# A change to a kernel

A Trainium2 kernel in Tile for eight cores. Each change is traced through the code before it is run; then its result is given, and at the end why.

## The inputs

From the reference program:

~~~python
kernel_name = 'mk_conv_attn_hybrid_d2_conv_nhwc96_eedcf0'
~~~

The reference program's inputs, by name, type and shape, before any split over the cores:

~~~text
x: bfloat16 [64, 55, 55, 96]
L0_conv_raw_kernel: bfloat16 [96, 25, 25]
L0_conv_bias: bfloat16 [96]
L1_attn_w1: bfloat16 [192, 96]
L1_attn_bn1_gamma: bfloat16 [192]
L1_attn_bn1_beta: bfloat16 [192]
L1_attn_bn1_mean: bfloat16 [192]
L1_attn_bn1_var: bfloat16 [192]
L1_attn_r: bfloat16 [192, 192]
L1_attn_i: bfloat16 [192, 192]
L1_attn_rb: bfloat16 [192]
L1_attn_ib: bfloat16 [192]
L1_attn_w2: bfloat16 [96, 192]
L1_attn_bn2_gamma: bfloat16 [96]
L1_attn_bn2_beta: bfloat16 [96]
L1_attn_bn2_mean: bfloat16 [96]
L1_attn_bn2_var: bfloat16 [96]
L1_ffn_W1: bfloat16 [384, 96]
L1_ffn_b1: bfloat16 [384]
L1_ffn_W2: bfloat16 [96, 384]
L1_ffn_b2: bfloat16 [96]
~~~

## The kernel

This version passes the check below. Parts that the changes do not touch are left out, as marked.

~~~python
import numpy as np
import ml_dtypes
import concourse.bass as bass
import concourse.tile as tile
from concourse import mybir
F16 = mybir.dt.float16
F32 = mybir.dt.float32
BF = mybir.dt.bfloat16
U16 = mybir.dt.uint16
U8 = mybir.dt.uint8
A = mybir.AluOpType
AF = mybir.ActivationFunctionType
X = mybir.AxisListType.X
S = 55
C = 96
CP = 98
H = 192
NK = 28
NG = 36
NB = 8
YP = 57
TOK = 2 * YP
def input_shard_spec():
    return {"x": (("core_a", "core_b", "hbm"), None, None, None)}
def _consts():
    ind = np.zeros((81, 19, 19, 19), np.float32)
    for dy in range(9):
        for dx in range(9):
            for qo in range(19):
                qi = qo + dy - 4
                if 0 <= qi < 19:
                    ind[dy * 9 + dx, qo, dx + 5, qi] = 1.0
    n = np.arange(S)
    k1 = np.arange(NK)
    isq = 1.0 / np.sqrt(S)
    ph = 2 * np.pi * np.outer(n, k1) / S
    f = np.zeros((TOK, 2, 2, NK))
    yy = n % 3 * 19 + n // 3
    for b in range(2):
        f[b * YP + yy, 0, b] = np.cos(ph) * isq
        f[b * YP + yy, 1, b] = -np.sin(ph) * isq
    k = k1[:, None] + S * n[None, :]
    th = 2 * np.pi * ((n[:, None, None] * k[None]) % (S * S)) / (S * S)
    d = np.zeros((128, NK, 112))
    d[0:S, :, 0:S] = np.cos(th) * isq
    d[64:64 + S, :, 0:S] = np.sin(th) * isq
    d[0:S, :, 56:56 + S] = -np.sin(th) * isq
    d[64:64 + S, :, 56:56 + S] = np.cos(th) * isq
    e = np.zeros((112, NK, 110))
    tk = th.transpose(2, 1, 0)
    e[0:S, :, 0:S] = np.cos(tk) * isq * 0.5
    e[56:56 + S, :, 0:S] = -np.sin(tk) * isq * 0.5
    e[0:S, :, S:] = np.sin(tk) * isq * 0.5
    e[56:56 + S, :, S:] = np.cos(tk) * isq * 0.5
    w = np.where(k1 == 0, 1.0, 2.0)[:, None]
    fi = np.zeros((NK, 2, 2, 2, YP))
    for b in range(2):
        fi[:, b, 0, b, 0:S] = np.cos(ph.T) * w * isq
        fi[:, b, 1, b, 0:S] = -np.sin(ph.T) * w * isq
        fi[0, b, 1, b, 0:S] = 1.0
    sel = np.zeros((5, 19, 2, 3, 5, TOK))
    for b in range(2):
        for py in range(3):
            for r in range(5):
                for q in range(19):
                    sel[r, q, b, py, r, b * YP + 3 * q + py] = 1.0
    im = np.zeros((C, CP))
    im[:, :C] = np.eye(C)
# ... lines 69 to 79 stand in the diff
        "eyeb": np.eye(128).astype(ml_dtypes.bfloat16),
    }
class Ctx:
    pass
# ... lines 84 to 96 stand in the diff
def _rsqrt(nc, out, v, scale=1.0, eps=1e-5):
    nc.vector.tensor_scalar(v, v, scale, eps, A.mult, A.add)
    nc.scalar.activation(v, v, AF.Sqrt)
    nc.vector.reciprocal(out, v)
# ... lines 101 to 107 stand in the diff
    for i, nm in enumerate(("gamma", "var", "beta", "mean")):
        ld(out=pv[:, i, :], in_=ins["L1_attn_bn1_" + nm][:].rearrange("(i p) -> p i", p=96))
    s1 = wp.tile([96, 2], F32, name="s1")
    b1 = wp.tile([96, 2], F32, name="b1")
    nc.vector.tensor_copy(s1[:], pv[:, 1, :])
    _rsqrt(nc, s1[:], s1[:])
    nc.vector.tensor_tensor(s1[:], s1[:], pv[:, 0, :], A.mult)
    nc.vector.tensor_tensor(b1[:], pv[:, 3, :], s1[:], A.mult)
    nc.vector.tensor_tensor(b1[:], pv[:, 2, :], b1[:], A.subtract)
    wf = wp.tile([96, 2, C], F32, name="wf")
    wm = wp.tile([96, 2], F32, name="wm")
    wa = wp.tile([96, 2, CP], F16, name="wa")
    for i in range(2):
        nc.vector.tensor_scalar(wf[:, i, :], wl[:, i, :], s1[:, i:i + 1], None, A.mult)
    nc.vector.tensor_reduce(wm[:], wf[:], X, A.add)
    nc.vector.tensor_scalar(wm[:], wm[:], 1.0 / C, None, A.mult)
    for i in range(2):
        nc.vector.tensor_scalar(wa[:, i, 0:C], wf[:, i, :], wm[:, i:i + 1], None, A.subtract)
    nc.vector.tensor_copy(wa[:, :, C], b1[:])
    nc.vector.memset(wa[:, :, C + 1:CP], 0.0)
    k.w1T = cp.tile([128, H], F16, name="w1T")
    nc.vector.memset(k.w1T[96:128], 0.0)
    ps = k.psum.tile([128, 2, 1024], F16, name="ps", tag="ps")
    for i in range(2):
        nc.tensor.transpose(ps[0:97, 0, i * 96:i * 96 + 96], wa[:, i, 0:97], cs["eye"][0:96, 0:96])
    nc.scalar.copy(k.w1T[0:97], ps[0:97, 0, 0:H])
    w2l = wp.tile([96, H], BF, name="w2l")
    ld(out=w2l[:], in_=ins["L1_attn_w2"][:, :])
    qv = wp.tile([96, 4], BF, name="qv")
    for i, nm in enumerate(("gamma", "var", "beta", "mean")):
        ld(out=qv[:, i:i + 1], in_=ins["L1_attn_bn2_" + nm][:].unsqueeze(1))
    s2 = wp.tile([96, 1], F32, name="s2")
    b2 = wp.tile([96, 1], F32, name="b2")
    nc.vector.tensor_copy(s2[:], qv[:, 1:2])
    _rsqrt(nc, s2[:], s2[:])
    nc.vector.tensor_tensor(s2[:], s2[:], qv[:, 0:1], A.mult)
    nc.vector.tensor_tensor(b2[:], qv[:, 3:4], s2[:], A.mult)
    nc.vector.tensor_tensor(b2[:], qv[:, 2:3], b2[:], A.subtract)
    w2d = wp.tile([96, 384], F16, name="w2d")
    nc.vector.memset(w2d[:], 0.0)
    nc.vector.tensor_scalar(w2d[:, 0:H], w2l[:], s2[:], None, A.mult)
    nc.vector.tensor_copy(w2d[:, 320:384], w2d[:, 128:H])
    b2h = wp.tile([96, 1], F16, name="b2h")
    nc.vector.tensor_copy(b2h[:], b2[:])
    ps2 = k.psum.tile([128, 2, 512], F32, name="ps", tag="ps")
    for i in range(3):
        nc.tensor.matmul(ps2[:, 0, i * CP:(i + 1) * CP], lhsT=w2d[:, i * 128:(i + 1) * 128], rhs=cs["im"][:],
                         start=True, stop=True)
    nc.tensor.matmul(ps2[0:CP, 1, 0:1], lhsT=cs["im"][:], rhs=b2h[:], start=True, stop=True)
    k.w2T = cp.tile([128, 3 * CP], F16, name="w2T")
    flat = ps2[:, 0, 0:3 * CP]
    nc.scalar.activation(k.w2T[:], flat, AF.Copy)
    k.b2c = cp.tile([CP, 1], F32, name="b2c")
    nc.vector.tensor_copy(k.b2c[:], ps2[0:CP, 1, 0:1])
    k.one = cp.tile([CP, S], F16, name="one")
    nc.vector.memset(k.one[:], 1.0)
    k.ones = cp.tile([128, 128], F16, name="ones")
    nc.vector.memset(k.ones[:], 1.0)
    prm = wp.tile([128, 2, 4], BF, name="prm")
    for i, nm in enumerate(("r", "i")):
        t = ins["L1_attn_" + nm]
        ld(out=prm[:, 0, i:i + 1], in_=bass.AP(t, 0, [[H + 1, 128], [1, 1]]))
        for q in range(2):
            ld(out=prm[q * 64:q * 64 + 64, 1, i:i + 1], in_=bass.AP(t, 128 * (H + 1), [[H + 1, 64], [1, 1]]))
    for i, nm in enumerate(("rb", "ib")):
        t = ins["L1_attn_" + nm]
        ld(out=prm[:, 0, 2 + i:3 + i], in_=t[0:128].unsqueeze(1))
        for q in range(2):
            ld(out=prm[q * 64:q * 64 + 64, 1, 2 + i:3 + i], in_=t[128:192].unsqueeze(1))
    k.prm = cp.tile([128, 2, 4], F32, name="prmf")
    nc.vector.tensor_copy(k.prm[:], prm[:])
    fl = wp.tile([128, 3, C + 1], BF, name="fl")
    ld(out=fl[:, :, 0:C], in_=ins["L1_ffn_W1"][:, :].rearrange("(i p) c -> p i c", p=128))
    ld(out=fl[:, :, C:C + 1], in_=ins["L1_ffn_b1"][:].rearrange("(i p o) -> p i o", p=128, o=1))
    fh = wp.tile([128, 3, C + 1], F16, name="fh")
    fq = wp.tile([128, 3, C + 1], F16, name="fq")
    nc.vector.tensor_copy(fh[:], fl[:])
    _quant(nc.vector, fq[:], fh[:])
    gl = wp.tile([96, 384], BF, name="gl")
    ld(out=gl[:], in_=ins["L1_ffn_W2"][:, :])
    gh = wp.tile([96, 384], F16, name="gh")
    gq = wp.tile([96, 384], F16, name="gq")
    nc.vector.tensor_copy(gh[:], gl[:])
    _quant(nc.vector, gq[:], gh[:])
    ps3 = k.psum.tile([128, 2, 1024], F16, name="ps", tag="ps")
    for i in range(3):
        nc.tensor.transpose(ps3[0:97, 0, i * 128:(i + 1) * 128], fq[:, i, :], cs["eye"][:])
        nc.tensor.transpose(ps3[:, 1, i * C:(i + 1) * C], gq[:, i * 128:(i + 1) * 128], cs["eye"][0:96, 0:96])
    k.f1T = cp.tile([128, 384], F16, name="f1T")
    nc.vector.memset(k.f1T[96:128], 0.0)
    k.f2T = cp.tile([128, 3, C], F16, name="f2T")
    nc.scalar.copy(k.f1T[0:97], ps3[0:97, 0, 0:384])
    nc.scalar.copy(k.f2T[:], ps3[:, 1, 0:3 * C].rearrange("p (a b) -> p a b", a=3))
    hl = wp.tile([1, C], BF, name="hl")
    ld(out=hl[:], in_=ins["L1_ffn_b2"][:].unsqueeze(0))
    hh = wp.tile([1, C], F16, name="hh")
    k.fb2 = cp.tile([128, 4, C], F16, name="fb2")
    nc.vector.memset(k.fb2[:], 0.0)
    nc.vector.tensor_copy(hh[:], hl[:])
    for i in range(4):
        _quant(nc.vector, k.fb2[0:1, i, :], hh[:])
def _evac(k, out, in_, n, relu=False):
    nc = k.nc
    ca, cv = 0.84 * n + 60, 1.05 * n + 70
    if k.la + ca <= k.lv + cv:
        k.la += ca
        if relu:
            nc.scalar.activation(out, in_, AF.Relu)
        else:
            nc.scalar.copy(out, in_)
    else:
        k.lv += cv
        if relu:
            nc.vector.tensor_scalar(out, in_, 0.0, None, A.max)
        else:
# ... lines 223 to 396 stand in the diff
        sd = k.sp.tile([128, 3, 14, 2, 56], F16, name="sd", bufs=1)
        for i in range(3):
            ab = k.sp.tile([128, 14, 112], F16, name="ab")
            for q0 in (0, 8):
                n = 8 if q0 == 0 else 6
                ps = k.psum.tile([128, 2, 512], F32, name="ps", tag="ps")
                hn2 = n // 2
                for q in range(n):
                    k1 = half * 14 + q0 + q
# ... lines 406 to 415 stand in the diff
                yield
            pc = 0 if i < 2 else 1
            rd, idg, rb, ib = (k.prm[:, pc, j:j + 1] for j in range(4))
            a_, b_ = ab[:, :, 0:56], ab[:, :, 56:112]
            W = 14 * 56
            tsef = k.sp.tile([128, 5, 14, 56], F16, name="tsef")
            nc.vector.tensor_scalar(tsef[:, 0], a_, rd, rb, A.mult, A.add)
            nc.scalar.activation(tsef[:, 1], b_, AF.Abs, scale=idg)
            nc.vector.tensor_scalar(tsef[:, 2], a_, idg, ib, A.mult, A.add)
            nc.vector.tensor_scalar(tsef[:, 3], b_, rd, None, A.mult)
            t, s, e, f, p = (tsef[:, j].rearrange("p a b -> p (a b)") for j in range(5))
            k.la += 840
            k.lv += 4000
            yield
            nc.vector.tensor_tensor(p, e, f, A.add)
            nc.vector.tensor_tensor(f, e, f, A.subtract)
            nc.vector.tensor_tensor(s, t, s, A.max)
            nc.vector.tensor_tensor(s, t, s, A.add)
            nc.vector.tensor_scalar(tsef[:, 3:5].rearrange("p a b c -> p (a b c)"),
                                    tsef[:, 3:5].rearrange("p a b c -> p (a b c)"), 0.0, None, A.max)
            nc.vector.tensor_scalar(sd[:, i, :, 0, :], tsef[:, 1], 0.0, None, A.max)
            nc.vector.tensor_tensor(sd[:, i, :, 1, :], tsef[:, 4], tsef[:, 3], A.subtract)
            yield
        for q0 in range(half * 14, half * 14 + 14, 4):
            nq = min(4, half * 14 + 14 - q0)
            ps = k.psum.tile([128, 2, 512], F32, name="ps", tag="ps")
            for q in range(nq):
                kk = q0 + q - half * 14
                o = ps[0:112, q // 2, q % 2 * 2 * CP:(q % 2 + 1) * 2 * CP]
                nc.tensor.matmul(o, lhsT=sd[:, 2, kk].rearrange("p s w -> p (s w)"), rhs=k.w2T[:, CP:3 * CP],
                                 start=True, stop=False)
                for b in range(2):
                    nc.tensor.matmul(o[:, b * CP:(b + 1) * CP], lhsT=sd[:, b, kk].rearrange("p s w -> p (s w)"),
                                     rhs=k.w2T[:, 0:CP], start=False, stop=(b == 1))
            if nq == 4:
                _evac(k, Yp[:, 2 * q0:2 * q0 + 8, :].rearrange("p (a n) c -> p a (n c)", a=2), ps[0:112, :, 0:4 * CP], 8 * CP)
# ... lines 452 to 476 stand in the diff
            nc.vector.tensor_copy(Ct[:, x0 + a:x0 + a + m, :].rearrange("p x c -> p (x c)"), ps[0:112, a // 10, 0:m * CP])
            k.lv += 0.53 * m * CP + 70
        yield
NCH = 7
class Chunk:
    pass
def _tail_stages(k, emit):
    nc, cs, tp = k.nc, k.cs, k.tp
    def load(ch):
        ch.tl = k.tl[ch.g % len(k.tl)]
        for b in range(2):
            nc.sync.dma_start(out=ch.tl[b * YP:b * YP + S, 0:ch.n, :], in_=k.tD[2 * ch.pr + b, :, ch.x0:ch.x0 + ch.n, :])
    def inv(ch):
        n, x0 = ch.n, ch.x0
        ps = k.psum.tile([128, 2, 512], F32, name="pt", tag="pt")
        ch.t2 = t2 = tp.tile([TOK, 8, CP], F16, name="t2", bufs=10)
        for a in range(0, n, 4):
            m = min(4, n - a)
            o = ps[0:TOK, a // 4, 0:m * CP]
            nc.tensor.matmul(o, lhsT=cs["fi"][:], rhs=k.Ct[ch.pr][:, x0 + a:x0 + a + m, :].rearrange("p x c -> p (x c)"),
                             start=True, stop=False)
            ov = o.rearrange("p (x c) -> p x c", c=CP)
            nc.tensor.matmul(ov[:, :, C], lhsT=cs["eye"][0:TOK, 0:TOK], rhs=k.mt[:, ch.pr, x0 + a:x0 + a + m],
                             start=False, stop=False)
            nc.tensor.matmul(ov[:, :, 0:C], lhsT=cs["eye"][0:TOK, 0:TOK], rhs=ch.tl[:, a:a + m, :],
                             start=False, stop=True)
        if n == 8:
            _evac(k, t2[:].rearrange("p (a x) c -> p a (x c)", a=2), ps[0:TOK, :, 0:4 * CP], 8 * CP)
        else:
            for a in range(0, n, 4):
                m = min(4, n - a)
                _evac(k, t2[:, a:a + m, :].rearrange("p x c -> p (x c)"), ps[0:TOK, a // 4, 0:m * CP], m * CP)
    def cen(ch):
        n = ch.n
        ch.xc = tp.tile([TOK, 8, C], F16, name="xc", bufs=3)
        nc.gpsimd.tensor_tensor(ch.xc[:, 0:n], ch.t2[:, 0:n, 0:C], ch.t2[:, 0:n, C:C + 1].broadcast_to([TOK, n, C]), A.subtract)
        ch.sq = tp.tile([TOK, 8, C], BF, name="sq2")
        nc.gpsimd.tensor_tensor(ch.sq[:, 0:n], ch.xc[:, 0:n], ch.xc[:, 0:n], A.mult)
    def var(ch):
        n = ch.n
        ch.v = tp.tile([TOK, 8], F32, name="v", bufs=3)
        nc.vector.tensor_reduce(ch.v[:, 0:n], ch.sq[:, 0:n], X, A.add)
        nc.vector.tensor_scalar(ch.v[:, 0:n], ch.v[:, 0:n], 1.0 / C, 1e-5, A.mult, A.add)
        nc.scalar.activation(ch.v[:, 0:n], ch.v[:, 0:n], AF.Sqrt)
        k.lv += 1100
        k.la += 60
    def nrm(ch):
        n = ch.n
        nc.vector.reciprocal(ch.v[:, 0:n], ch.v[:, 0:n])
        ch.xn = tp.tile([TOK, 8, C], F16, name="xn")
        nc.gpsimd.tensor_tensor(ch.xn[:, 0:n], ch.xc[:, 0:n], ch.v[:, 0:n].unsqueeze(2).broadcast_to([TOK, n, C]), A.mult)
    def qx(ch):
        n = ch.n
        _quant(nc.vector, ch.xn[:, 0:n], ch.xn[:, 0:n])
        ch.xT = k.xT[ch.g % 2]
        ps = k.psum.tile([128, 2, 1024], F16, name="pt", tag="pt")
        for i in range(n):
            nc.tensor.transpose(ps[0:C, 0, i * TOK:(i + 1) * TOK], ch.xn[:, i, :], cs["eye"][0:TOK, 0:TOK])
        nc.vector.tensor_copy(ch.xT[0:C, 0:n, :].rearrange("p x t -> p (x t)"), ps[0:C, 0, 0:n * TOK])
        k.lv += 900
    def f1(ch, blk):
        n = ch.n
        if blk == 0:
            ch.hq = tp.tile([128, 3, 8 * TOK], F16, name="hq", bufs=2)
        hid = ch.hq
        ps = k.psum.tile([128, 2, 512], F32, name="pt", tag="pt")
# ... lines 543 to 546 left out
        if n == 8:
            _evac(k, hid[:, blk, :].rearrange("p (a t) -> p a t", a=2), ps[:, :, 0:4 * TOK], 8 * TOK, relu=True)
        else:
            for a in range(0, n, 4):
                m = min(4, n - a)
                _evac(k, hid[:, blk, a * TOK:(a + m) * TOK], ps[:, a // 4, 0:m * TOK], m * TOK, relu=True)
    def qh(ch):
        n = ch.n
        _quant(nc.vector, ch.hq[:, :, 0:n * TOK], ch.hq[:, :, 0:n * TOK])
        k.lv += 800
    def f2(ch):
        n = ch.n
        ps = k.psum.tile([128, 2, 512], F32, name="pt", tag="pt")
        ch.y = y = tp.tile([TOK, 8, C], F16, name="y")
# ... lines 561 to 569 left out
        if n == 8:
            _evac(k, y[:].rearrange("p (a x) c -> p a (x c)", a=2), ps[0:TOK, :, 0:4 * C], 8 * C)
        else:
            for a in range(0, n, 4):
                m = min(4, n - a)
                _evac(k, y[:, a:a + m, :].rearrange("p x c -> p (x c)"), ps[0:TOK, a // 4, 0:m * C], m * C)
    def fin(ch):
        n = ch.n
        ot = tp.tile([TOK, 8, C], BF, name="ot", bufs=2)
        nc.gpsimd.tensor_tensor(ot[:, 0:n], ch.y[:, 0:n], ch.t2[:, 0:n, 0:C], A.add)
        emit(ch.pr, ot, ch.x0, n)
    return [(load, 0), (inv, 2), (cen, 3), (var, 4), (nrm, 5), (qx, 6), (lambda c: f1(c, 0), 7), (lambda c: f1(c, 1), 7),
            (lambda c: f1(c, 2), 7), (qh, 8), (f2, 9), (fin, 10)]
def _pipeline(k, emit):
    npair = NB // 2
    res = []
    k.Ct = res
    stages = _tail_stages(k, emit)
    last = max(d for _, d in stages)
    chunks = []
    for pr in range(npair):
        for ci in range(NCH):
            ch = Chunk()
            ch.pr, ch.x0, ch.n, ch.g = pr, ci * 8, min(8, S - ci * 8), len(chunks)
            chunks.append(ch)
    _load_tn(k, 0)
    NS = 14 + 12 + 2 * (3 * 4 + 4) + 7 + 3
    spec = iter(())
    done = 0
    def advance(upto):
        nonlocal done
        while done < upto:
            if next(spec, "end") == "end":
                done = 10 ** 9
                return
            done += 1
    calls = len(stages)
    for step in range(len(chunks) + last):
        if step < 2:
            if step == 0:
                spec = _spectral(k, 0, res)
                advance(10 ** 8)
        t = step - 2
        if 0 <= t < len(chunks) and t % NCH == 0:
            advance(10 ** 8)
            pr = t // NCH + 1
            spec = _spectral(k, pr, res) if pr < npair else iter(())
            done = 0
        si = 0
        for fn, dly in sorted(stages, key=lambda s: -s[1]):
            c = step - dly
            si += 1
            if 0 <= c < len(chunks):
                fn(chunks[c])
            if t >= 0:
                advance(((t % NCH) * calls + si) * NS / (NCH * calls))
    advance(10 ** 8)
def _compute(tc, ins, emit):
    k = Ctx()
    nc = tc.nc
    k.nc, k.tc, k.la, k.lv = nc, tc, 0, 0
    k.late_loads = []
    k.tD = nc.dram_tensor("t_spill", [NB, S, S, C], F16)
    k.tDv = k.tD[:, :, :, :].rearrange("b y x c -> b y (x c)")
    k.tnD = nc.dram_tensor("tn_spill", [NB // 2, C, 60 * TOK], F16)
# ... lines 635 to 653 stand in the diff
                nc.gpsimd.memset(k.tl[i][:], 0.0)
            for i in range(2):
                nc.gpsimd.memset(k.xT[i][96:128], 0.0)
                nc.vector.memset(k.xT[i][96:97], 1.0)
            _pipeline(k, emit)
def kernel(tc, ins, outs):
    from concourse.kernels.custom_comms.mesh import tile_mesh_allgather_device
    nc = tc.nc
    out = outs[0][:, :, :, :].rearrange("(r p b) y x c -> p r b (y x c)", r=8, b=2)
    mine = [nc.dram_tensor("mine%d" % i, [2, S * S * C], BF) for i in range(4)]
    every = [nc.dram_tensor("every%d" % i, [8, 2, S * S * C], BF) for i in range(4)]
    def emit(pr, ot, x0, n):
        for b in range(2):
            nc.sync.dma_start(out=mine[pr][b].rearrange("(y x c) -> y x c", y=S, x=S)[:, x0:x0 + n, :],
                              in_=ot[b * YP:b * YP + S, 0:n])
        if x0 + n == S:
            tile_mesh_allgather_device(tc, every[pr][:], mine[pr][:], replica_groups=[list(range(8))])
            nc.sync.dma_start(out=out[pr], in_=every[pr][:])
    _compute(tc, ins, emit)
~~~

## The check

Each version is built for the chip and then run in the instruction-level simulator with its race detector on. The run must end, and the outputs must be finite and agree with the reference within bounds. A version can fail by a data race, a semaphore race, a deadlock, NaN or inf, wrong values, a read of memory that it has not written, or a refusal by the build. The simulator fills memory that was never written with NaN and refuses most reads of bytes that still belong to an earlier tile. Tile gives a tile its slot at its first write; tiles of one tag take their slots in the order in which the code first writes them, while other ready work may be reordered; a deadlock over slots is found when the kernel is built.

## Change 1, to the kernel above

~~~diff
--- before.py
+++ after.py
@@ -69,11 +69,12 @@
     im[:, C] = 1.0 / C
     h = np.float16
     return {
-        "ind": ind.reshape(81, -1).astype(ml_dtypes.bfloat16),
+        "ind": np.pad(ind.reshape(81, -1), ((0, 15), (0, 0))).astype(ml_dtypes.bfloat16),
+        "perm": np.eye(95).reshape(5, 19, 5, 19).transpose(0, 1, 3, 2).reshape(95, 95).astype(h),
         "f": f.reshape(TOK, -1).astype(h),
         "d": d.reshape(128, -1).astype(h),
         "e": e.reshape(112, -1).astype(h),
-        "sel": sel.reshape(95, -1).astype(h),
+        "sel": np.pad(sel.reshape(95, -1), ((0, 0), (0, 14))).astype(h),
         "fi": fi.reshape(112, TOK).astype(h),
         "im": im.astype(h),
         "eye": np.eye(128).astype(h),
@@ -84,13 +85,19 @@
 def _load_consts(k):
     nc, cp = k.nc, k.cpool
     k.cs = {}
-    for name, arr in _consts().items():
+    k.cd = _consts()
+    for name, arr in k.cd.items():
+        if name == "ind":
+            continue
         dt = F16 if arr.dtype == np.float16 else BF
         dr = nc.inline_tensor(arr, "cst_" + name)
-        t = (k.wpool if name in ("ind", "sel") else cp).tile(list(arr.shape), dt, name="c_" + name)
-        eng = nc.sync if name in ("ind", "eyeb") else nc.gpsimd
-        k.late_loads.append((eng, t, dr)) if name not in ("ind", "eyeb") else eng.dma_start(out=t[:], in_=dr[:, :])
+        t = (k.wpool if name in ("sel", "perm") else cp).tile(list(arr.shape), dt, name="c_" + name)
+        if name in ("eye", "eyeb"):
+            nc.sync.dma_start(out=t[:], in_=dr[:, :])
+        else:
+            k.late_loads.append((t, dr))
         k.cs[name] = t
+KI = 128
 MAGIC = 1.5 * 2.0 ** 31
 def _quant(eng, out16, in16):
     eng.tensor_scalar(out16.bitcast(U16), in16.bitcast(U16), MAGIC, MAGIC, A.add, A.subtract)
@@ -101,7 +108,9 @@
 def _prep_weights(k, ins):
     nc, cp, wp = k.nc, k.cpool, k.wpool
     cs = k.cs
-    ld = nc.gpsimd.dma_start
+    for t, dr in k.late_loads:
+        nc.scalar.dma_start(out=t[:], in_=dr[:, :])
+    ld = nc.scalar.dma_start
     wl = wp.tile([96, 2, C], BF, name="wl")
     ld(out=wl[:], in_=ins["L1_attn_w1"][:, :].rearrange("(i p) c -> p i c", p=96))
     pv = wp.tile([96, 4, 2], BF, name="pv")
@@ -223,174 +232,213 @@
             nc.vector.tensor_copy(out, in_)
 def _conv_phase(k, ins):
     nc, cs, tc = k.nc, k.cs, k.tc
+    HB = NB // 2
+    GH = HB * NG
     with tc.tile_pool(name="conv", bufs=1) as vp:
-        G = NB * NG
         kl = vp.tile([C, 625], BF, name="kl")
         nc.scalar.dma_start(out=kl[:], in_=ins["L0_conv_raw_kernel"][:, :, :].rearrange("c a b -> c (a b)"))
-        xu = vp.tile([95, G, C], BF, name="xu")
+        ind = vp.tile([128, 6860], BF, name="ind")
+        ir = nc.inline_tensor(k.cd["ind"], "cst_ind")
+        for i, eng in enumerate((nc.sync, nc.scalar, nc.sync)):
+            eng.dma_start(out=ind[0:96, i * 2287:min(6859, (i + 1) * 2287)], in_=ir[:, i * 2287:min(6859, (i + 1) * 2287)])
+        Tf = vp.tile([128, 3 * C * 95], BF, name="T")
+        T = Tf[:].rearrange("p (d c m) -> p d c m", d=3, c=C)
+        xu = vp.tile([128, 2 * GH, C], BF, name="xu")
+        zr = nc.inline_tensor(np.zeros((1, 3 * C * 95 + 288), ml_dtypes.bfloat16), "cst_zero")
         x = ins["x"]
-        xj = xu[:].rearrange("p (b j x) c -> p b j (x c)", j=4, x=3)
-        nc.vector.memset(xj[:, :, 3, :], 0.0)
-        zd = nc.inline_tensor(np.zeros((5, NB, 24 * C), ml_dtypes.bfloat16), "cst_zero")
-        nc.gpsimd.dma_start(out=xu[18::19].rearrange("p (b g) c -> p b (g c)", g=NG)[:, :, 12 * C:], in_=zd[:, :, :])
-        for j, r, py in [(j, r, py) for j in range(4) for r in range(5 if j < 3 else 3) for py in range(3)]:
+        kT = vp.tile([128, C], BF, name="kT")
+        nc.vector.memset(kT[64:128], 0.0)
+        nc.gpsimd.memset(ind[96:128, :].bitcast(F32), 0.0)
+        nc.gpsimd.memset(xu[96:128, 0:GH].bitcast(F32), 0.0)
+        nc.vector.memset(xu[96:128, GH:].bitcast(F32), 0.0)
+        def zero(dst, np_, *dims):
+            nc.scalar.dma_start(out=dst, in_=bass.AP(zr, 0, [[0, np_]] + [list(d) for d in dims]))
+        zero(Tf[95:96, :], 1, (1, 3 * C * 95))
+        zero(xu[95:96].rearrange("p g c -> p (g c)"), 1, (1, 2 * GH * C))
+        zero(xu[18:95:19].rearrange("p (b g) c -> p b (g c)", g=NG)[:, :, 12 * C:], 5, (0, NB), (1, 24 * C))
+        xg = xu[:].rearrange("p (g j t) c -> p g j (t c)", j=4, t=3)
+        zero(xg[57:76, :, 3, C:], 19, (0, 3 * NB), (1, 2 * C))
+        zero(xg[76:95, :, 3, :], 19, (0, 3 * NB), (1, 3 * C))
+        for n, (j, r, py) in enumerate([(j, r, py) for j in range(4) for r in range(5 if j < 3 else 4) for py in range(3)]):
             nq = 19 if py == 0 else 18
-            src = bass.AP(x, (py * S + 15 * j + 3 * r) * C, [[3 * S * C, nq], [S * S * C, NB], [1, 3 * C]])
+            w = 3 * C if (j, r) != (3, 3) else C
+            src = bass.AP(x, (py * S + 15 * j + 3 * r) * C, [[3 * S * C, nq], [S * S * C, NB], [1, w]])
             dst = xu[r * 19:r * 19 + nq].rearrange("q (b g) c -> q b (g c)", g=NG)
             g0 = (py * 12 + j * 3) * C
-            (nc.sync, nc.scalar)[(py + r) % 2].dma_start(out=dst[:, :, g0:g0 + 3 * C], in_=src)
-        for py in range(3):
-            nq = 19 if py == 0 else 18
-            src = bass.AP(x, (py * S + 54) * C, [[3 * S * C, nq], [S * S * C, NB], [1, C]])
-            dst = xu[57:57 + nq].rearrange("q (b g) c -> q b (g c)", g=NG)
-            nc.sync.dma_start(out=dst[:, :, (py * 12 + 9) * C:(py * 12 + 10) * C], in_=src)
+            (nc.gpsimd if n % 4 == 3 else nc.sync).dma_start(out=dst[:, :, g0:g0 + w], in_=src)
         kt = vp.tile([C, 9, 9], BF, name="kt")
-        nc.vector.tensor_copy(kt[:], kl[:].rearrange("c (a b) -> c a b", a=25)[:, 0::3, 0::3])
-        nc.vector.memset(kt[:, 4, 4:5], 0.0)
+        nc.scalar.copy(kt[:], kl[:].rearrange("c (a b) -> c a b", a=25)[:, 0::3, 0::3])
+        nc.scalar.mul(kt[:, 4, 4:5], kt[:, 4, 4:5], 0.0)
         kps = k.psum.tile([128, 2, 1024], BF, name="ps", tag="ps")
         nc.tensor.transpose(kps[0:81, 0, 0:C], kt[:].rearrange("c a b -> c (a b)"), cs["eyeb"][0:C, 0:C])
-        kT = vp.tile([81, C], BF, name="kT")
-        nc.vector.tensor_copy(kT[:], kps[0:81, 0, 0:C])
+        nc.scalar.copy(kT[0:81], kps[0:81, 0, 0:C])
         cb = vp.tile([95, C], BF, name="cb")
         nc.scalar.dma_start(out=cb[:], in_=ins["L0_conv_bias"][:].partition_broadcast(95))
         cbh = vp.tile([95, C], F16, name="cbh")
         nc.vector.tensor_copy(cbh[:], cb[:])
-        T = vp.tile([95, 3, C, 95], BF, name="T")
-        iv = cs["ind"][:].rearrange("t (o w) -> t o w", o=19)
+        nc.gpsimd.memset(T[0:95, 2, :, 0:19], 0.0)
+        nc.vector.memset(Tf[96:128, :].bitcast(F32), 0.0)
+        k.lv += 13000
+        iv = ind[:, 0:6859].rearrange("t (o w) -> t o w", o=19)
         for d in range(3):
-            for m0 in range(0, 95, 10):
-                n = min(10, 95 - m0)
+            ms = range(0, 95) if d == 1 else range(0, 76) if d == 0 else range(19, 95)
+            for m0 in range(ms[0], ms[-1] + 1, 10):
+                n = min(10, ms[-1] + 1 - m0)
                 tp = k.psum.tile([128, 2, 512], F32, name="ps", tag="ps")
                 for m in range(m0, m0 + n):
                     r0, q0 = m // 19, m % 19
                     R0 = 5 * (d - 1) - r0 + 9
                     nc.tensor.matmul(tp[0:95, (m - m0) // 5, (m - m0) % 5 * C:((m - m0) % 5 + 1) * C],
-                                     lhsT=iv[:, q0, R0 * 19:R0 * 19 + 95], rhs=kT[:], start=True, stop=True)
+                                     lhsT=iv[0:KI, q0, R0 * 19:R0 * 19 + 95], rhs=kT[0:KI], start=True, stop=True)
                 if n == 10:
                     src = tp[0:95, :, 0:480].rearrange("p a (m c) -> p a m c", c=C)
-                    dst = T[:, d, :, m0:m0 + n].rearrange("p c (a m) -> p a m c", a=2)
+                    dst = T[0:95, d, :, m0:m0 + n].rearrange("p c (a m) -> p a m c", a=2)
+                    _evac(k, dst, src, 96 * n)
                 else:
-                    src = tp[0:95, 0, 0:480].rearrange("p (m c) -> p m c", c=C)
-                    dst = T[:, d, :, m0:m0 + n].rearrange("p c m -> p m c")
-                _evac(k, dst, src, 96 * n)
-        u = xu[:].bitcast(F16)
-        st = k.psum.tile([128, 2, 512], F32, name="ps", tag="ps")
-        xv = xu[:].rearrange("p (b j) c -> p b j c", j=12)
-        CH = 6
-        sq = None
-        for c0 in range(0, C, 2):
-            cp_ = k.psum.tile([128, 2, 512], F32, name="ps", tag="ps")
-            for i in range(2):
-                c = c0 + i
-                o = cp_[0:95, i, 0:G]
-                ov = o.rearrange("p (b j) -> p b j", j=12)
-                nc.tensor.matmul(o, lhsT=T[:, 1, c, :], rhs=xu[:, :, c], start=True, stop=False)
-                nc.tensor.matmul(ov[:, :, 3:12], lhsT=T[:, 0, c, :], rhs=xv[:, :, 0:9, c], start=False, stop=False)
-                nc.tensor.matmul(ov[:, :, 0:9], lhsT=T[:, 2, c, :], rhs=xv[:, :, 3:12, c], start=False, stop=True)
-            nc.vector.scalar_tensor_tensor(
-                u[:, :, c0:c0 + 2].rearrange("p g c -> p c g"), cp_[0:95, :, 0:G], 1.0,
-                xu[:, :, c0:c0 + 2].rearrange("p g c -> p c g"), A.add, A.mult)
-            if (c0 + 2) % CH == 0:
-                a = c0 + 2 - CH
-                nc.vector.tensor_tensor(u[:, :, a:a + CH], u[:, :, a:a + CH],
-                                        cbh[:, a:a + CH].unsqueeze(1).broadcast_to([95, G, CH]), A.add)
-                sq = k.vpool2.tile([95, CH, G], BF, name="sq")
-                nc.scalar.activation(sq[:], u[:, :, a:a + CH].rearrange("p g c -> p c g"), AF.Square)
-                for c in range(a, a + CH):
-                    nc.tensor.matmul(st[0:95, 0, 0:G], lhsT=cs["eye"][0:95, 0:95], rhs=u[:, :, c],
+                    for a in range(0, n, 5):
+                        e = min(5, n - a)
+                        _evac(k, T[0:95, d, :, m0 + a:m0 + a + e].rearrange("p c m -> p m c"),
+                              tp[0:95, a // 5, 0:e * C].rearrange("p (m c) -> p m c", c=C), 96 * e)
+        uf = xu[:].bitcast(F16)
+        mean = vp.tile([95, GH], F32, name="mean")
+        var = vp.tile([95, GH], F32, name="var")
+        m2 = vp.tile([95, GH], F32, name="m2")
+        rs = vp.tile([95, GH], F16, name="rs")
+        mh = vp.tile([95, GH], F16, name="mh")
+        sts = {}
+        def conv(hf):
+            xs = xu[:, hf * GH:(hf + 1) * GH, :]
+            u = uf[:, hf * GH:(hf + 1) * GH, :]
+            xv = xs.rearrange("p (b j) c -> p b j c", j=12)
+            st = sts[hf] = k.psum.tile([128, 2, 512], F32, name="st", tag="st", bufs=1)
+            def stats(sq, a):
+                for c in range(a, a + 6):
+                    nc.tensor.matmul(st[0:95, 0, 0:GH], lhsT=cs["eye"][:, 0:95], rhs=u[:, :, c],
                                      start=(c == 0), stop=(c == C - 1))
-                    nc.tensor.matmul(st[0:95, 1, 0:G], lhsT=cs["eyeb"][0:95, 0:95], rhs=sq[:, c - a, :],
+                    nc.tensor.matmul(st[0:95, 1, 0:GH], lhsT=cs["eyeb"][:, 0:95], rhs=sq[:, c - a, :],
                                      start=(c == 0), stop=(c == C - 1))
-        mean = vp.tile([95, G], F32, name="mean")
-        var = vp.tile([95, G], F32, name="var")
-        m2 = vp.tile([95, G], F32, name="m2")
-        rs = vp.tile([95, G], F16, name="rs")
-        nc.vector.tensor_scalar(mean[:], st[0:95, 0, 0:G], 1.0 / C, None, A.mult)
-        nc.vector.tensor_tensor(m2[:], mean[:], mean[:], A.mult)
-        nc.vector.scalar_tensor_tensor(var[:], st[0:95, 1, 0:G], 1.0 / C, m2[:], A.mult, A.subtract)
-        nc.vector.tensor_scalar(var[:], var[:], 0.0, None, A.max)
-        with nc.allow_low_precision("unit-scale factor"):
-            _rsqrt(nc, rs[:], var[:])
-        mh = vp.tile([95, G], F16, name="mh")
-        nc.vector.tensor_copy(mh[:], mean[:])
-        sv = cs["sel"][:].rearrange("p (b y r t) -> p b y r t", b=2, y=3, r=5)
-        mps = k.psum.tile([128, 2, 512], F32, name="ps", tag="ps")
-        for pr in range(NB // 2):
-            for r in range(5):
-                for b in range(2):
-                    for py in range(3):
-                        g0 = (2 * pr + b) * NG + py * 12
-                        nc.tensor.matmul(mps[0:TOK, 0, (pr * 5 + r) * 12:(pr * 5 + r + 1) * 12],
-                                         lhsT=sv[:, b, py, r, :], rhs=mh[:, g0:g0 + 12],
-                                         start=(b == 0 and py == 0), stop=(b == 1 and py == 2))
-            nc.vector.tensor_copy(k.mt[:, pr].rearrange("p (j r x) -> p j r x", r=5, x=3),
-                                  mps[0:TOK, 0, pr * 60:(pr + 1) * 60].rearrange("p (r j x) -> p j r x", r=5, x=3))
-        for j, r, py in [(j, r, py) for j in range(4) for r in range(5 if j < 3 else 3) for py in range(3)]:
-            nq = 19 if py == 0 else 18
-            dst = bass.AP(k.tD, (py * S + 15 * j + 3 * r) * C, [[3 * S * C, nq], [S * S * C, NB], [1, 3 * C]])
-            src = u[r * 19:r * 19 + nq].rearrange("q (b g) c -> q b (g c)", g=NG)
-            g0 = (py * 12 + j * 3) * C
-            nc.sync.dma_start(out=dst, in_=src[:, :, g0:g0 + 3 * C])
-        for py in range(3):
-            nq = 19 if py == 0 else 18
-            dst = bass.AP(k.tD, (py * S + 54) * C, [[3 * S * C, nq], [S * S * C, NB], [1, C]])
-            src = u[57:57 + nq].rearrange("q (b g) c -> q b (g c)", g=NG)
-            nc.sync.dma_start(out=dst, in_=src[:, :, (py * 12 + 9) * C:(py * 12 + 10) * C])
-        for b in range(NB):
-            gs = slice(b * NG, (b + 1) * NG)
-            tn = k.vpool2.tile([95, NG, C], F16, name="tn")
-            (nc.gpsimd if b % 4 == 3 else nc.vector).tensor_tensor(
-                tn[:], u[:, gs, :], rs[:, gs].unsqueeze(2).broadcast_to([95, NG, C]), A.mult)
-            if b % 2 == 0:
-                tt = k.vpool2.tile([C, 12, 5, 2, 3, 19], F16, name="tt")
-            for hf in range(2):
-                tp = k.psum.tile([128, 2, 1024], F16, name="ps", tag="ps")
-                for i in range(18):
-                    jp, py = hf * 6 + i // 3, i % 3
-                    nc.tensor.transpose(tp[0:C, i // 9, i % 9 * 96:i % 9 * 96 + 95], tn[:, py * 12 + jp, :],
-                                        cs["eye"][0:95, 0:95])
-                for a in range(2):
-                    j0 = hf * 6 + a * 3
-                    for py in range(3):
-                        _evac(k, tt[:, j0:j0 + 3, :, b % 2, py, :],
-                              tp[0:C, a, 0:864].rearrange("p (j y t) -> p j y t", y=3, t=96)[:, :, py, 0:95]
-                              .rearrange("p j (r q) -> p j r q", r=5), 285)
-            if b % 2 == 1:
-                nc.scalar.dma_start(out=k.tnD[b // 2], in_=tt[:].rearrange("p j r b y q -> p (j r b y q)"))
+            prev = None
+            for c0 in range(0, C, 6):
+                cp_ = k.psum.tile([128, 2, 512], F32, name="ps", tag="ps")
+                for i in range(6):
+                    c = c0 + i
+                    o = cp_[0:95, i // 3, i % 3 * GH:(i % 3 + 1) * GH]
+                    ov = o.rearrange("p (b j) -> p b j", j=12)
+                    nc.tensor.matmul(o, lhsT=T[:, 1, c, :], rhs=xs[:, :, c], start=True, stop=False)
+                    nc.tensor.matmul(ov[0:76, :, 3:12], lhsT=T[:, 0, c, 0:76], rhs=xv[:, :, 0:9, c], start=False, stop=False)
+                    nc.tensor.matmul(ov[:, :, 0:9], lhsT=T[:, 2, c, :], rhs=xv[:, :, 3:12, c], start=False, stop=True)
+                if prev is not None:
+                    stats(*prev)
+                ub = u[0:95, :, c0:c0 + 6]
+                nc.vector.scalar_tensor_tensor(
+                    ub.rearrange("p g (a c) -> p a c g", a=2), cp_[0:95, :, 0:3 * GH].rearrange("p a (c g) -> p a c g", c=3),
+                    1.0, xs[0:95, :, c0:c0 + 6].rearrange("p g (a c) -> p a c g", a=2), A.add, A.mult)
+                nc.vector.tensor_tensor(ub, ub, cbh[:, c0:c0 + 6].unsqueeze(1).broadcast_to([95, GH, 6]), A.add)
+                sq = k.vpool2.tile([128, 6, GH], BF, name="sq")
+                nc.scalar.activation(sq[:], u[:, :, c0:c0 + 6].rearrange("p g c -> p c g"), AF.Square)
+                k.lv += 1500
+                k.la += 800
+                prev = (sq, c0)
+                yield
+            stats(*prev)
+        def spill():
+            for n, (j, r, py) in enumerate([(j, r, py) for j in range(4) for r in range(5 if j < 3 else 4) for py in range(3)]):
+                nq = 19 if py == 0 else 18
+                w = 3 * C if (j, r) != (3, 3) else C
+                dst = bass.AP(k.tD, (py * S + 15 * j + 3 * r) * C, [[3 * S * C, nq], [S * S * C, NB], [1, w]])
+                src = uf[r * 19:r * 19 + nq].rearrange("q (b g) c -> q b (g c)", g=NG)
+                g0 = (py * 12 + j * 3) * C
+                nc.sync.dma_start(out=dst, in_=src[:, :, g0:g0 + w])
+        def post(hf):
+            st = sts[hf]
+            u = uf[:, hf * GH:(hf + 1) * GH, :]
+            nc.vector.tensor_scalar(mean[:], st[0:95, 0, 0:GH], 1.0 / C, None, A.mult)
+            nc.vector.tensor_tensor(m2[:], mean[:], mean[:], A.mult)
+            nc.vector.scalar_tensor_tensor(var[:], st[0:95, 1, 0:GH], 1.0 / C, m2[:], A.mult, A.subtract)
+            nc.vector.tensor_scalar(var[:], var[:], 0.0, None, A.max)
+            with nc.allow_low_precision("unit-scale factor"):
+                _rsqrt(nc, rs[:], var[:])
+            nc.vector.tensor_copy(mh[:], mean[:])
+            yield
+            for b in range(HB):
+                gs = slice(b * NG, (b + 1) * NG)
+                tn = k.vpool2.tile([95, NG, C], F16, name="tn")
+                (nc.gpsimd if (b % 2 if hf == 0 else b == 1) else nc.vector).tensor_tensor(
+                    tn[:], u[0:95, gs, :], rs[:, gs].unsqueeze(2).broadcast_to([95, NG, C]), A.mult)
+                yield
+                if b % 2 == 0:
+                    tt = k.vpool2.tile([C, 12, 2, 285], F16, name="tt")
+                for h in range(2):
+                    tp = k.psum.tile([128, 2, 1024], F16, name="ps", tag="ps")
+                    for i in range(18):
+                        jp, py = h * 6 + i // 3, i % 3
+                        nc.tensor.transpose(tp[0:C, i // 9, i % 9 * 96:i % 9 * 96 + 95], tn[:, py * 12 + jp, :], cs["perm"][:])
+                    for a in range(2):
+                        _evac(k, tt[:, h * 6 + a * 3:h * 6 + a * 3 + 3, b % 2, :].rearrange("p j (y t) -> p j y t", y=3),
+                              tp[0:C, a, 0:864].rearrange("p (j y t) -> p j y t", j=3, y=3)[:, :, :, 0:95], 650)
+                    yield
+                if b % 2 == 1:
+                    nc.sync.dma_start(out=k.tnD[hf * 2 + b // 2], in_=tt[:].rearrange("p j b t -> p (j b t)"))
+            mps = k.psum.tile([128, 2, 512], F32, name="ps", tag="ps")
+            for p2 in range(HB // 2):
+                for r in range(5):
+                    for b in range(2):
+                        for py in range(3):
+                            g0 = (2 * p2 + b) * NG + py * 12
+                            nc.tensor.matmul(mps[:, 0, (p2 * 5 + r) * 12:(p2 * 5 + r + 1) * 12],
+                                             lhsT=cs["sel"][:, ((b * 3 + py) * 5 + r) * TOK:((b * 3 + py) * 5 + r) * TOK + 128], rhs=mh[:, g0:g0 + 12],
+                                             start=(b == 0 and py == 0), stop=(b == 1 and py == 2))
+                nc.vector.tensor_copy(k.mt[:, hf * 2 + p2].rearrange("p (j r x) -> p j r x", r=5, x=3),
+                                      mps[0:TOK, 0, p2 * 60:(p2 + 1) * 60].rearrange("p (r j x) -> p j r x", r=5, x=3))
+            yield
+        def run(*gens):
+            gens = list(gens)
+            while gens:
+                for g in list(gens):
+                    if next(g, "end") == "end":
+                        gens.remove(g)
+        run(conv(0))
+        _prep_weights(k, ins)
+        run(post(0), conv(1))
+        spill()
+        run(post(1))
 def _load_tn(k, pr):
-    k.nc.sync.dma_start(out=k.tnT[0:C].rearrange("p x t -> p (x t)"), in_=k.tnD[pr])
+    k.nc.sync.dma_start(out=k.tnT[0:C, 0:60 * TOK], in_=k.tnD[pr])
 def _spectral(k, pr, res):
     nc, cs = k.nc, k.cs
     mid, tnT = k.mid, k.tnT
-    hT = mid.tile([TOK, 64, H], F16, name="hT", tag="m0")
-    nc.gpsimd.memset(hT[:, S:64, :], 0.0)
+    hT = mid.tile([TOK, H, 64], F16, name="hT", tag="m0")
+    nc.gpsimd.memset(hT[:, :, S:64], 0.0)
     for x0 in range(0, S, 4):
         n = min(4, S - x0)
         ps = k.psum.tile([128, 2, 512], F32, name="ps", tag="ps")
         for x in range(x0, x0 + n):
             j, r, px = x // 15, x % 15 // 3, x % 3
             i = x - x0
-            nc.tensor.matmul(ps[0:TOK, i // 2, i % 2 * H:(i % 2 + 1) * H],
-                             lhsT=tnT[:, (j * 3 + px) * 5 + r, :], rhs=k.w1T[:], start=True, stop=True)
+            o = (j * 3 + px) * 5 * TOK + r
+            nc.tensor.matmul(ps[:, i // 2, i % 2 * H:(i % 2 + 1) * H],
+                             lhsT=tnT[:, o:o + 636:5], rhs=k.w1T[:], start=True, stop=True)
         if n == 4:
-            _evac(k, hT[:, x0:x0 + n, :].rearrange("p (a x) h -> p a (x h)", a=2), ps[0:TOK, :, 0:2 * H], 4 * H, relu=True)
+            _evac(k, hT[:, :, x0:x0 + n].rearrange("p h (a x) -> p a x h", a=2),
+                  ps[0:TOK, :, 0:2 * H].rearrange("p a (x h) -> p a x h", x=2), 4 * H, relu=True)
         else:
             for a in range(0, n, 2):
                 m = min(2, n - a)
-                _evac(k, hT[:, x0 + a:x0 + a + m, :].rearrange("p x h -> p (x h)"),
-                      ps[0:TOK, a // 2, 0:m * H], m * H, relu=True)
+                _evac(k, hT[:, :, x0 + a:x0 + a + m].rearrange("p h x -> p x h"),
+                      ps[0:TOK, a // 2, 0:m * H].rearrange("p (x h) -> p x h", x=m), m * H, relu=True)
         yield
     if pr + 1 < NB // 2:
         _load_tn(k, pr + 1)
-    Af = mid.tile([128, H, 56], F16, name="Af", tag="m1")
+    Af = mid.tile([128, 56, H], F16, name="Af", tag="m1")
     for hh in range(0, H, 16):
         ps = k.psum.tile([128, 2, 512], F32, name="ps", tag="ps")
         for i in range(16):
             for ri in range(2):
                 nc.tensor.matmul(ps[ri * 64:ri * 64 + 64, i // 8, i % 8 * 56:i % 8 * 56 + 56],
-                                 lhsT=hT[:, :, hh + i], rhs=cs["f"][:, ri * 56:(ri + 1) * 56],
+                                 lhsT=hT[:, hh + i, :], rhs=cs["f"][:, ri * 56:(ri + 1) * 56],
                                  start=True, stop=True, tile_position=(0, ri * 64))
-        _evac(k, Af[:, hh:hh + 16, :].rearrange("p (a h) w -> p a (h w)", a=2), ps[:, :, 0:448], 896)
+        _evac(k, Af[:, :, hh:hh + 16].rearrange("p w (a h) -> p a h w", a=2),
+              ps[:, :, 0:448].rearrange("p a (h w) -> p a h w", h=8), 896)
         yield
     Yp = mid.tile([112, 56, CP], F16, name="Yp", tag="m0")
     for half in range(2):
@@ -406,10 +454,10 @@
                     o = ps[:, q // hn2, q % hn2 * 112:(q % hn2 + 1) * 112]
                     rhs = cs["d"][:, k1 * 112:(k1 + 1) * 112]
                     if i < 2:
-                        nc.tensor.matmul(o, lhsT=Af[:, 0:128, i * NK + k1], rhs=rhs, start=True, stop=True)
+                        nc.tensor.matmul(o, lhsT=Af[:, i * NK + k1, 0:128], rhs=rhs, start=True, stop=True)
                     else:
                         for b in range(2):
-                            nc.tensor.matmul(o[b * 64:b * 64 + 64], lhsT=Af[:, 128:H, b * NK + k1], rhs=rhs,
+                            nc.tensor.matmul(o[b * 64:b * 64 + 64], lhsT=Af[:, b * NK + k1, 128:H], rhs=rhs,
                                              start=True, stop=True, tile_position=(0, b * 64))
                 nc.scalar.copy(ab[:, q0:q0 + n, :].rearrange("p (a k) w -> p a (k w)", a=2), ps[:, :, 0:hn2 * 112])
                 k.la += 0.84 * n * 112 + 60
@@ -452,25 +500,27 @@
             else:
                 _evac(k, Yp[:, 2 * q0:2 * q0 + 4, :].rearrange("p n c -> p (n c)"), ps[0:112, 0, 0:4 * CP], 4 * CP)
             yield
-    Bz = mid.tile([CP, NK, 2, 110], F16, name="Bz", tag="m1")
+    Bz = mid.tile([CP, S * 112 + 16], F16, name="Bz", tag="m1")
+    bx = Bz[:, 0:S * 112].rearrange("p (x k b r) -> p k b r x", k=NK, b=2, r=2)
+    nc.gpsimd.memset(Bz[:, S * 112:], 0.0)
     for q0 in range(0, NK, 4):
         ps = k.psum.tile([128, 2, 512], F32, name="ps", tag="ps")
         for q in range(8):
             k1, b = q0 + q // 2, q % 2
             nc.tensor.matmul(ps[0:CP, q // 4, q % 4 * 110:(q % 4 + 1) * 110], lhsT=Yp[:, 2 * k1 + b, :],
                              rhs=cs["e"][:, k1 * 110:(k1 + 1) * 110], start=True, stop=True)
-        _evac(k, Bz[:, q0:q0 + 4].rearrange("p (a k) b w -> p a (k b w)", a=2), ps[0:CP, :, 0:440], 880)
+        _evac(k, Bz[:, 0:S * 112].rearrange("p (x w) -> p w x", w=112)[:, q0 * 4:q0 * 4 + 16].rearrange("p (a w) x -> p a w x", a=2),
+              ps[0:CP, :, 0:440].rearrange("p a (w x) -> p a w x", x=S), 880)
         yield
     for b in range(2):
-        nc.gpsimd.tensor_scalar(Bz[:, 0, b, S:2 * S], k.one[:], k.b2c[:], None, A.mult)
+        nc.gpsimd.tensor_scalar(bx[:, 0, b, 1, :], k.one[:], k.b2c[:], None, A.mult)
     Ct = mid.tile([112, S, CP], F16, name="Ct", tag="Ct", bufs=2)
     res.append(Ct)
-    bv = Bz[:].rearrange("p k b (r x) -> p (k b r) x", r=2)
     for x0 in range(0, S, 20):
         n = min(20, S - x0)
         ps = k.psum.tile([128, 2, 1024], F16, name="ps", tag="ps")
         for i in range(n):
-            nc.tensor.transpose(ps[0:112, i // 10, i % 10 * CP:(i % 10 + 1) * CP], bv[:, :, x0 + i],
+            nc.tensor.transpose(ps[:, i // 10, i % 10 * CP:(i % 10 + 1) * CP], Bz[:, (x0 + i) * 112:(x0 + i) * 112 + 128],
                                 cs["eye"][0:CP, 0:CP])
         for a in range(0, n, 10):
             m = min(10, n - a)
@@ -635,19 +685,17 @@
     with tc.tile_pool(name="cst", bufs=1) as k.cpool:
         k.mt = k.cpool.tile([TOK, NB // 2, 60], F16, name="mt")
         with tc.tile_pool(name="wprep", bufs=1) as k.wpool, tc.tile_pool(name="conv2", bufs=2) as k.vpool2, \
-                tc.tile_pool(name="psum", bufs=4, space=bass.MemoryType.PSUM) as k.psum:
+                tc.tile_pool(name="psum", bufs=3, space=bass.MemoryType.PSUM) as k.psum:
             _load_consts(k)
-            for eng, t, dr in k.late_loads:
-                eng.dma_start(out=t[:], in_=dr[:, :])
-            _prep_weights(k, ins)
             _conv_phase(k, ins)
         with tc.tile_pool(name="mid", bufs=1) as k.mid, \
                 tc.tile_pool(name="sp", bufs=2) as k.sp, tc.tile_pool(name="tp", bufs=2) as k.tp,  \
                 tc.tile_pool(name="per", bufs=1) as pp, \
                 tc.tile_pool(name="psum2", bufs=2, space=bass.MemoryType.PSUM) as k.psum:
-            k.tnT = pp.tile([128, 60, TOK], F16, name="tnT")
-            nc.gpsimd.memset(k.tnT[96:128], 0.0)
-            nc.vector.memset(k.tnT[96:97], 1.0)
+            k.tnT = pp.tile([128, 60 * TOK + 72], F16, name="tnT")
+            one = float(np.array([1, 1], np.float16).view(np.float32)[0])
+            nc.vector.memset(k.tnT[96:128, 0:60 * TOK].bitcast(F32), one)
+            nc.vector.memset(k.tnT[:, 60 * TOK:], 0.0)
             k.xT = [pp.tile([128, 8, TOK], F16, name="xT%d" % i) for i in range(2)]
             k.tl = [pp.tile([TOK, 8, C], F16, name="tl%d" % i) for i in range(4)]
             for i in range(4):
~~~

### Trace

1. Hunks in order.
   - `_consts`: `ind` padded to 96 rows; new `perm` [95,95]; `sel` padded by 14 columns to 3434.
   - `_load_consts`: `ind` skipped; `eye`, `eyeb` loaded at once; the rest go to `late_loads`.
   - `_prep_weights`: issues the late loads, now on the scalar queue.
   - `_conv_phase`: tiles `ind`, `Tf`, `xu`, `kT` on 128 partitions with zero fills; T built with bands skipped; conv in two halves (GH=144) as generators; new PSUM tag `st`, bufs=1; `tt` layout; `mps` with 128 outputs.
   - `_spectral`: `hT`, `Af`, `Bz` relaid; 128-wide stationary slices.
   - `_compute`: `psum` bufs 4→3; `tnT` flat with 72 extra columns, rows 96..127 set to ones.

2. Names and order. `cs["ind"]` disappears; are its readers gone? `iv = ind[:, 0:6859]` reads the new tile. The first half, `run(conv(0))`, uses only `eye` and `eyeb`, both loaded in `_load_consts`. `perm` and `sel` are first read in `post`, which follows `_prep_weights(k, ins)` and its loads. `late_loads` is iterated after being filled. This closes.

3. Operand coverage for K=128.
   - `ind`: chunks 0..2287, 2287..4574, 4574..6859 on rows 0..95; rows 96..127 memset. Column 6859 of rows 0..95 is unwritten, but `iv` stops at 6859.
   - `kT`: rows 64..127 are zeroed, then `nc.scalar.copy(kT[0:81]` overwrites 0..80. Rows 81..127 stay zero; the overlap is a tracked write after write.
   - `Tf`: row 95 by DMA (27360 elements), rows 96..127 by memset (27360 is even, so the F32 view is whole).
   - `xu`: row 95 takes 27648 = 27360+288 zeros, exactly the length of `zr`; rows 96..127 are memset in two halves.

4. Do `xu` rows 0..94 have holes? Row q=18 for py=1,2 (groups 12..35) is zeroed at partitions 18,37,56,75,94, which are five. For j=3, r=3 only x=54 is loaded (`w = C`), and `xg[57:76, :, 3, C:]` zeros the other two. For j=3, r=4 nothing is loaded and `xg[76:95, :, 3, :]` is zeroed. `xg` has 24 = 3*NB groups, which matches the source dims. Loads write disjoint bytes; overlapping zero fills write the same value and are ordered by dependency. No hole.

5. Skipped bands of T. For d=0 the tap distance is -5+r_in-r_out, which must be at least -4, so r_out ≤ 3 and m<76: `range(0, 76)` is written and only `T[:, 0, c, 0:76]` is read. For d=2, 5+r_in-r_out ≤ 4 gives r_out ≥ 1, m≥19; columns 0..18 are read and come from `nc.gpsimd.memset(T[0:95, 2, :, 0:19], 0.0)`. Loop trips: d=0 has m0=0..70, the last n=6, split e=5 then e=1; d=1 ends with n=5; d=2 ends at m0=89, n=6. The largest row start is R0=13 for d=2, r0=1: 247+95=342, inside 361. Complete.

6. Accumulation in `cp_`. Channels 0..2 lie in bank 0 at columns 0, 144, 288 (end 432), channels 3..5 in bank 1. Each channel runs its three matmuls before the next `start=True`. Could that start spoil earlier sums? The Trainium skill's PSUM page says `first_mm` clears bits, not data, and no earlier channel is resumed. The middle matmul covers partitions 0..75; the first already set the bits on the three quadrants, and the third adds over 0..94. Correct.

7. `st` has one slot of two banks, one group per bank, started at c=0 and stopped at c=95. Half 1 needs the slot while `post(0)` reads it? `next(post(0))` issues the mean and var reads before its first yield, before `conv(1)` is entered. The first write of the new `st` waits for those reads, which wait only for earlier matmuls and earlier vector operations. `stats(*prev)` is called after the next chunk's convs, reading `sq` with two slots; `sq` trip n waits for stats of n-2, already issued. No cycle. Three `ps` slots of two banks plus `st` is 8 banks exactly. Each `ps` tile is drained by an operation written beside it.

8. In-place overwrite: does a later matmul read xs after `ub` became F16? Channel c is read only by its own matmuls, all before the vector write of c0..c0+5, and halves use disjoint groups. Rows 95..127 remain zero for `stats` and `Square`. Spill and `post(1)` come after `run(post(0), conv(1))`, so every channel of both halves is final.

9. `scalar_tensor_tensor` now names three free dims. Output and in1: strides 3,1,96 counts 2,3,144, folding to 6×144. PSUM input: 512,144,1, folding to 2×432. All carry 864 elements. Only one tensor input is PSUM, and both SBUF patterns start at partition 0. The Trainium skill does not give this instruction's dim limit; each operand fits two free dims when folded separately. A small build risk stays.

10. Permutation. `perm` maps row r*19+q to column q*5+r. The Trainium skill's TensorE page gives a transpose as `in.T @ identity`, so a permutation there reorders columns. Whether the simulator multiplies by it is the remaining dependence. Column t of plane jp is then jp*570+b*285+py*95+q*5+r = jp*570+5*(b*57+py*19+q)+r. The reader uses `o = (j*3+px)*5*TOK + r`, step 5: the same token order as `yy`. Odd transpose length 95 zeroes column 95 of each 96-column cell, which evacuation skips (`[:, :, :, 0:95]`).

11. Bounds of the widened reads. `o:o+636:5` gives 128 columns; a bound over all planes is 6270+4+636=6910 ≤ 6912, the tail being zeroed. `sel`: 29*114+128=3434. `Bz`: 54*112+128=6176=55*112+16, tail zeroed. Ones in `tnT` rows 97..127 meet `w1T` rows zeroed by `memset(k.w1T[96:128])`, so only bias row 96 acts. Each bounded read lands on written bytes.

12. Relaid spectral tiles. `hT[:, hh+i, :]` has columns 0..54 by evacuation (last n=3 as 2+1), 55..63 by memset. `Af[:, i*NK+k1, 0:128]` matches `p w (a h)`. `Bz`: w = q0*4+a*8+(q%4)*2+r = k1*4+b*2+r, the row order of `fi`; the bias goes to k=0, r=1, as before. `hf*2+b//2` and `hf*2+p2` give pairs 0..3.

13. Space in the conv phase: constants about 17.6 KB, `wprep` 14.3 KB, `conv` 128.0 KB (Tf 54720, xu 55296, ind 13720), `conv2` 44.6 KB (sq 3456, tn 13824, tt 27360). The total is about 204500 bytes plus roughly 1 KB of padding, against about 208 KiB. The later phase gains 144 bytes in `tnT`; `Bz` stays under `Af`'s 21504 in tag m1. It fits.

14. Weighing. No definite fault was found. The riskiest new access is the 128-column stride-5 read of `tnT`, closed by `nc.vector.memset(k.tnT[:, 60 * TOK:], 0.0)`. The residual doubts are the folded three-free-dim vector operand at build and the permutation used as a transpose identity. The forecast is that the version passes.

Verdict before the run: it passes the check (chance of passing: 77 in 100).

### Result

The version passed the check.

## Why change 1 passed

A near version read memory that it had not written, or went out of bounds:

~~~text
concourse.bass_interp.WorkerFailure: Worker process crashed during simulation: 1 (exit code 1), 2 (exit code 1), 3 (exit code 1), 4 (exit code 1), 5 (exit code 1), 6 (exit code 1), 7 (exit code 1), 8 (exit code 1)
Worker 1 raised RuntimeError: Attempt to read data for sbuf tensor c_eye_114 (id: 14) accessed memory that's uninitialized
(The other workers' errors are in this exception's `raised`, and on stderr.)
~~~

From that version to this one:

~~~diff
--- before.py
+++ after.py
@@ -93,5 +93,5 @@
         dr = nc.inline_tensor(arr, "cst_" + name)
         t = (k.wpool if name in ("sel", "perm") else cp).tile(list(arr.shape), dt, name="c_" + name)
-        if name == "eyeb":
+        if name in ("eye", "eyeb"):
             nc.sync.dma_start(out=t[:], in_=dr[:, :])
         else:
~~~

`run(conv(0))` is placed before `_prep_weights(k, ins)`, and after the change only the latter issues the DMAs kept in `late_loads`. Inside `conv(0)`, `stats` reads a constant: `lhsT=cs["eye"][:, 0:95]`. In this version `if name in ("eye", "eyeb"):` starts that load on the sync queue in `_load_consts`, so the write comes first in program order and the matmul waits for it.

The near version had `if name == "eyeb":`. There `eye` went to `late_loads`, and its DMA was traced only after all of `conv(0)`. The read then had no earlier write to depend on. The later load could only be ordered behind the read. The message names `c_eye_114` as uninitialized, which fits. It names no instruction, but in the code the only readers of `cs["eye"]` traced before that load are the `stats` matmuls of `conv(0)`.

The deciding rule is that Tile builds dependences from program order and the simulator refuses a plain matmul's read of unwritten bytes. The refusal comes from the check's description and the message; the dependences are Tile's tracking of each tile's earlier accesses.

The other deferred constants have no reader in `conv(0)`: `im` is first read in `_prep_weights`, after the loads there, `perm` and `sel` in `post`, and the spectral ones later still. `kT` uses `eyeb`, which both versions load early. The unmodified kernel was protected because it ran the whole `late_loads` loop and `_prep_weights` before `_conv_phase`.

The trace in hindsight. The forecast was right. Step 2 decided it: it names `eye` and `eyeb` as the constants that `run(conv(0))` uses and ties them to the early load in `_load_consts`. That is exactly the line the near version lacked. However, step 14 ranked the stride-5 read of `tnT` as the riskiest access; the near run shows that the load order of `eye` was a real place to break. The result settles, for the build and simulator, step 9's doubt about the vector operands with three free dims and step 10's about `perm` as the transpose operand. It shows nothing about either on a chip.

To carry over. When setup code with deferred loads moves behind a first compute phase, list every constant that phase reads, including reads inside nested helpers such as `stats`, and check that each load is issued earlier in program order.
